# A change to a kernel

A Trainium2 kernel in raw Bass. Each change is traced through the code before it is run; then its result is given, and at the end why.

## The kernel

This version passes the check below. Parts that the changes do not touch are left out, as marked.

~~~python
import math
from contextlib import ExitStack
import concourse.bass as bass
from concourse import mybir
ALU = mybir.AluOpType
ACT = mybir.ActivationFunctionType
F32 = mybir.dt.float32
F16 = mybir.dt.float16
BF16 = mybir.dt.bfloat16
I32 = mybir.dt.int32
U32 = mybir.dt.uint32
AX = mybir.AxisListType
ds = bass.ds
P = 128
N = 6250
D = 256
E = 100000
NT = -(-N // P)
NP = NT * P
LAST = N - (NT - 1) * P
TS = 7
NS = NT // TS
SS = TS * P
HALVES = ((0, 4), (4, 3))
EPS = 1e-5
HEADS0, DH0 = 8, 64
ET = 784
CT = 4
# ... lines 29 to 31 left out
W = 128
HEAD = 4
RING = 5
HOTS = 4
LOADS = 7
AGG_WORDS = HOTS * CT * W + RING * CT * D
HI = NP // P
DT = 13
ND = DT * P
FIRST = 392
BN = 8
# ... lines 43 to 51 left out
def edge_groups():
    def mean_below(n):
        return E * math.sqrt(n / N)
    def tiles(n, g):
# ... lines 56 to 67 left out
RBLOCKS = -(-ROWS // P)
# ... lines 69 to 92 left out
MT = 2 * MP
# ... lines 94 to 102 left out
    def __init__(self, engine, sem, turn=0, per_turn=0, start=0):
        self.engine, self.sem, self.base, self.k = engine, sem, turn * per_turn + start, 0
    def done(self, instruction):
        instruction.then_inc(self.sem, 1)
        self.k += 1
        return instruction
# ... lines 109 to 114 left out
        self.sem, self.base = sem, 0
# ... lines 116 to 119 left out
class Carver:
    def __init__(self, region, words):
        self.region, self.words, self.at = region, words, 0
    def take(self, shape, dtype=F32):
        n = 1
        for s in shape:
            n *= s
        size = {F32: 4, I32: 4, U32: 4, BF16: 2, F16: 2}[dtype]
        words = -(-n * size // 4)
        assert self.at + words <= self.words, (self.at, words, self.words)
        view = self.region[:, self.at:self.at + words]
        self.at += words
        if dtype is not F32:
            view = view.bitcast(dtype)
        if len(shape) == 2:
            view = view.rearrange("p (a b) -> p a b", b=shape[1])
        elif len(shape) == 3:
            view = view.rearrange("p (a b c) -> p a b c", b=shape[1], c=shape[2])
        elif len(shape) == 4:
            view = view.rearrange("p (a b c d) -> p a b c d", b=shape[1], c=shape[2], d=shape[3])
        return view
class Core:
    def __init__(self, nc, ctx, inputs, out):
        self.nc, self.ctx, self.inp, self.out = nc, ctx, inputs, out
        def dram(name, shape, dtype=F32):
            return nc.dram_tensor(name, shape, dtype, kind="Internal").ap()
        self.turned = dram("turned_weights", (P, NBLOCKS * P))
        self.xn_tab = dram("xn_table", (NP, 2 * D), F16)
        self.h_tab = dram("h_table", (NP, 2 * D), F16)
        self.xn3_tab = dram("xn3_table", (NP, D))
# ... lines 150 to 161 left out
        self.x1_tab = dram("x1_table", (NP, D))
        self.x2_tab = dram("x2_table", (NP, D))
        self.xnT = self.sb("xnT", [P, 2, NP], F32)
        self.agg = self.sb("agg", [P, 3, NP], F32)
# ... lines 166 to 169 left out
        self.iota = self.sb("iota", [P, W], F32)
        self.src = self.sb("src_i", [P, ET], I32)
        self.dloc = self.sb("dloc", [P, ET + CT], F32)
# ... lines 173 to 177 left out
        self.dis = self.sb("dis_node", [P, NT], F32)
        self.m0 = self.sb("m0", [P, 2, D], F32)
        self.idx = self.sb("index_columns", [P, CT], I32)
        self.w_rest = self.sb("slow_weights_rest", [P, CT], F32)
        self.w_now = self.sb("slow_weights_now", [P, 3, CT], BF16)
# ... lines 183 to 188 stand in the diff
        rows_tail = Carver(self.agg.rearrange("p a b -> p (a b)"), 3 * NP - ET)
        rows_tail.at = 3 * NP - ET - 3 * ROWS
# ... lines 191 to 193 left out
        self.early_parts = self.sb("early_weight_lists", [P, 2, EARLY_ROWS, 2], F32)
        self.h16 = self.xnT.rearrange("p a b -> p (a b)").bitcast(F16).rearrange("p (t d) -> p t d", d=2 * D)
        self.x_all = self.scr[:, SCR - NT * D:SCR].rearrange("p (t d) -> p t d", d=D)
# ... lines 197 to 202 stand in the diff
        self.node_of = slots.take([MT], I32)
        self.result_at = self.sb("result_row_of_node", [P, 2, NT], I32)
        self.pair_expert = self.sb("expert_of_tile_pair", [P, MP], I32)
        self.bd64 = self.sb("diagonal_blocks64", [P, P], F32)
        self.bd32 = self.sb("diagonal_blocks32", [P, P], F32)
# ... lines 208 to 215 left out
    def sb(self, name, shape, dtype):
        return self.ctx.enter_context(self.nc.sbuf_tensor(name, shape, dtype))
    def kept_sem(self, name):
        return self.ctx.enter_context(self.nc.semaphore(name))
    def sem(self, name):
        sem = self.nc.alloc_semaphore(name=name)
        self.phase_sems.append(sem)
        return sem
# ... lines 224 to 236 left out
    def columns(self, name):
        at, n = COLUMNS_AT[name]
        return self.cols[:, at:at + n]
# ... lines 240 to 265 left out
class WeightTurning:
    GROUPS = NBLOCKS // 4
    BANKS = (4, 5, 6)
# ... lines 269 to 278 left out
        for name, r0, rows, cols in TURNED:
# ... lines 280 to 295 left out
    def tensor(self, pe):
        c = self.c
        pe.wait_ge(c.constants.sem, c.constants.at(16 * self.n_loads))
        for q in range(self.GROUPS + 1):
            bank = self.BANKS[q % len(self.BANKS)]
# ... lines 301 to 308 left out
    def scalar(self, a):
        c = self.c
        for q in range(self.GROUPS + 1):
            bank = self.BANKS[q % len(self.BANKS)]
            a.wait_ge(self.turned, q + 1)
            if q < self.GROUPS:
                a.activation(self.flat[:, q * 512:(q + 1) * 512], c.psum[:, bank, :], ACT.Copy).then_inc(self.copied, 1)
            else:
                a.activation(c.cols[:], c.psum[:, bank, 0:NCOL], ACT.Copy)
def prepare_edges(c):
    nc = c.nc
    part = Carver(c.agg.rearrange("p a b -> p (a b)"), 2 * NP)
    rows = ET // RB
# ... lines 322 to 332 left out
    dst_i, high, splits = part.take([ET], I32), part.take([ET]), c.sem("destinations_split")
# ... lines 334 to 337 left out
    vec, root, turn, most = c.sem("edges_vec"), c.sem("edges_root"), c.sem("edges_turned"), c.sem("edges_most")
    n_dst = (RB - 1) * RP * P
    with nc.Block() as block:
# ... lines 341 to 376 left out
        def _(v):
            v.memset(dst_r[0:RP, RB - 1, :], N).then_inc(fill, 1)
            v.memset(src_r[0:RP, RB - 1, :], 0).then_inc(fill, 1)
            v.memset(att_r[0:RP, RB - 1, :], 0.0).then_inc(fill, 1)
            v.memset(c.x_all[:, NT - 1, :], 0.0).then_inc(fill, 1)
# ... lines 382 to 387 stand in the diff
            step.done(v.tensor_copy(lists[0:RP, 0, :], dst_r[0:RP].rearrange("p b j -> p (b j)")))
            step.wait()
# ... lines 390 to 401 left out
            split.wait()
            split.done(v.tensor_single_scalar(dst_i, dst_i, 7, ALU.arith_shift_right))
            split.wait()
            split.done(v.tensor_copy(c.dst_high, dst_i))
            split.done(v.tensor_copy(high, dst_i))
            split.wait()
# ... lines 408 to 455 left out
class Dense:
# ... lines 457 to 483 left out
    def places(self, t):
# ... lines 485 to 537 left out
    def tensor(self, pe, t):
        c = self.c
        if t < self.nb:
            for r in BANK_ROWS[t]:
# ... lines 542 to 547 left out
                pe.matmul(c.psum[:, 5 + t % 2, at:at + wide * HI], self.place_hot[:, n % self.ring, :],
                          self.code_hot[:, n % self.ring, 0:wide * HI], start=(k == 0), stop=(k == count - 1),
                          skip_group_check=True).then_inc(self.rows_used, 1)
# ... lines 551 to 569 left out
class WeightedDense(Dense):
# ... lines 571 to 578 left out
    def bank(self, t):
# ... lines 580 to 584 left out
        part, j = {"code": (0, 0), "low": (0, 1), "weight": (1, 0), "ratio": (1, 1)}[what]
# ... lines 586 to 625 left out
    def tensor(self, pe, t):
        c = self.c
        if t < self.nb:
            for r in BANK_ROWS[t]:
# ... lines 630 to 637 left out
                pe.matmul(out, self.place_hot[:, u, 0, :], self.code_hot[:, u, 0:wide * HI], start=(k == 0), stop=False,
                          skip_group_check=True)
# ... lines 640 to 644 left out
        if 0 <= tile < self.dt and q >= 0:
# ... lines 646 to 649 left out
            for h in range(HI * q // self.SLICES, HI * (q + 1) // self.SLICES):
                pe.matmul(c.psum[:, 7, :], self.adjacency[:, tile % 2, h, :], self.x16[:, h, :], start=(h == 0), stop=False,
                          skip_group_check=True)
# ... lines 653 to 655 left out
class StoredDense:
# ... lines 657 to 674 left out
    def bank(self, tile):
# ... lines 676 to 678 left out
    def load(self, a, tile):
        a.dma_start(self.adjacency[:, tile % 2, :, :].rearrange("p h n -> p (h n)"), self.c.adjacency_tab[tile]
                    ).then_inc(self.loaded[tile % 2], 16)
# ... lines 682 to 691 left out
    def vector(self, v, t):
# ... lines 693 to 700 left out
        if tile is not None:
# ... lines 702 to 704 left out
            v.tensor_copy(c.small1[:], self.bank(tile)[:, 0:D]).then_inc(self.halves, 1)
            v.wait_ge(self.halves, tile * 2 + 1)
            v.tensor_tensor(c.small1[:], c.small1[:], self.bank(tile)[:, D:2 * D], ALU.add).then_inc(self.halves, 1)
# ... lines 708 to 726 left out
class Side:
    turn, steps, tiles = 2, 0, NT
# ... lines 729 to 736 left out
    def sync_first(self, sp):
        pass
# ... lines 739 to 745 stand in the diff
    hot_ready, summed, added = S("onehot_ready"), S("chunk_summed"), S("window_added")
    idx_ready, begun, now_ready = S("indices_ready"), c.passed, S("slow_destinations_ready")
# ... lines 748 to 753 stand in the diff
    flag = c.flag_i[0:1, 0:1]
    side = side or Side()
    n_chunks = NC - start
    n_parts = 6 if "weight" in slots else 0
    unset_cleared = c.sem("unset_sums_cleared") if unset is not None else None
    class Values:
        def __init__(self, way):
            self.at = dict(c.agg_at[way])
        def hot(self, n):
# ... lines 763 to 771 left out
        def parts(self, n):
# ... lines 773 to 775 left out
    fast, slow = Values("fast"), Values("slow")
    def products(pe, b, u, hot_b, weight):
# ... lines 778 to 790 stand in the diff
        window = acc[:, :, ds(first, W)]
        if split:
            return v.scalar_tensor_tensor(window, bank[b], 1.0 / XS, window, ALU.mult, ALU.add)
        return v.tensor_tensor(window, window, bank[b], ALU.add)
    n_steps = side.tiles * side.turn + side.steps
# ... lines 796 to 812 left out
    with nc.Block() as block:
        @block.vector
        def _(v):
            v.sem_inc(added, 2)
            is_slow = v.value_load(flag, min_val=0, max_val=1)
# ... lines 818 to 830 stand in the diff
                        dense.vector(v, t)
                if dense and dense.loads:
                    v.wait_ge(dense.loaded, 16)
                dense_turns(0)
                for k in range(hots - 1):
# ... lines 836 to 852 left out
            with v.Else():
                side_alone(v, side.vector)
                if unset is not None:
                    v.memset(unset, 0.0).then_inc(unset_cleared, 1)
                    v.wait_ge(unset_cleared, 1)
                with v.Fori(0, NC) as ch:
                    v.wait_ge(summed, slow.summed(ch * NT))
                    if "weight" in slots:
                        def part_ready(n):
                            return slow.parts(ch * n_parts + n)
                        v.tensor_scalar(c.w_rest[:], c.w[:, ds(ch * CT, CT)], XS, None, ALU.mult).then_inc(parts_ready, 1)
# ... lines 864 to 870 left out
                    v.tensor_copy(c.idx[:], c.src[:, ds(ch * CT, CT)]).then_inc(idx_ready, 1)
# ... lines 872 to 875 left out
                    with v.Fori(0, NT) as win:
# ... lines 877 to 880 left out
                        v.wait_ge(hot_ready, slow.hot(n + 1))
                        v.tensor_scalar(c.dst_now[:], c.dst_now[:], float(-W), None, ALU.add).then_inc(now_ready, 1)
                        v.wait_ge(summed, slow.summed(n + 1))
                        v.wait_ge(added, slow.added(n))
                        add_window(v, win * W, 0).then_inc(added, 1)
        @block.tensor
        def _(pe):
            pe.sem_inc(summed, HEAD)
# ... lines 889 to 893 left out
            with pe.If(is_slow < 1):
                for k in range(n_chunks):
# ... lines 896 to 901 left out
                    products(pe, k % 2, k % ring, k % hots,
                             lambda t: parts[:, :, k * CT + t]).then_inc(summed, 1)
                    for step in side_steps(k):
                        side.tensor(pe, *step)
            with pe.Else():
                side_alone(pe, side.tensor)
                with pe.Fori(0, NC) as ch:
                    with pe.Fori(0, NT) as win:
                        pe.wait_ge(hot_ready, slow.hot(ch * NT + win + 1))
# ... lines 911 to 916 left out
        def _(g):
# ... lines 918 to 929 left out
            with g.Else():
                with g.Fori(0, NC) as ch:
                    g.wait_ge(idx_ready, slow.idx(ch + 1))
                    g.sem_inc(begun, 1)
# ... lines 934 to 954 left out
    for way, counts in c.agg_at.items():
# ... lines 956 to 962 left out
        for u in range(ring):
            turns = len(range(u, n_chunks, ring)) if way == "fast" else NC if u == 0 else 0
            counts[f"rows_landed{u}"] += 16 * CT * turns
BT = 14
BLOCKS = ET // BT // NS
def count_degrees(c):
# ... lines 969 to 977 stand in the diff
    vec, root, turned, copied = c.sem("norm1_vec"), c.sem("norm1_root"), c.sem("norm1_turned"), c.sem("norm1_copied")
    PER = 5
    MIDDLE = NS // 2
    counts = c.psum[0:NT, 7, 0:P]
# ... lines 982 to 990 stand in the diff
        def _(v):
            with v.Fori(0, NS) as s:
                step = Chain(v, vec, s, PER)
                for n in range(BLOCKS):
# ... lines 995 to 1000 left out
                    if n == 1:
                        step.wait()
                        v.sem_inc(c.passed, 1)
# ... lines 1004 to 1019 left out
        def _(a):
            def step(s):
                a.wait_ge(vec, s * PER + 3)
                a.activation(rstd, rstd, ACT.Sqrt).then_inc(root, 1)
                a.wait_ge(vec, s * PER + PER)
# ... lines 1025 to 1032 left out
            weights.scalar(a)
            with a.Fori(MIDDLE, NS) as s:
                step(s)
        @block.tensor
# ... lines 1037 to 1048 stand in the diff
                        pe.wait_ge(copied, s)
                        for k in range(2):
                            for t in range(TS):
# ... lines 1052 to 1084 left out
def list_edges(c):
    nc = c.nc
    part = Carver(c.agg.rearrange("p a b -> p (a b)"), 3 * NP - ET - 3 * ROWS)
    counts, countsT, node = part.take([P])[0:NT, :], part.take([NT]), part.take([NT])
    pairs = []
# ... lines 1090 to 1109 left out
    made, vec, turned, loaded, stored = (c.sem("list_constants"), c.sem("list_vec"), c.sem("list_turned"),
# ... lines 1111 to 1126 left out
    with nc.Block() as block:
# ... lines 1128 to 1139 left out
        def _(v):
# ... lines 1141 to 1172 left out
            width = RBLOCKS * P
# ... lines 1174 to 1219 left out
        def _(pe):
# ... lines 1221 to 1223 left out
            for j in range(RBLOCKS):
                n = sizes[j]
                out = c.psum[0:n, 6, j:j + 1]
                pe.matmul(out, c.row_shift[0:1, j * P:j * P + n], c.ones[0:1, 0:1], start=True, stop=False,
                          skip_group_check=True)
                mine = [q for q in pairs if q[0] == j]
                for q in mine:
                    lhs = c.ones[:, 0:n] if q[2] is None else mask[:, q[2], 0:n]
                    last = pe.matmul(out, lhs, countsT[:, q[1]:q[1] + 1], start=False, stop=(q is mine[-1]),
                                     skip_group_check=True)
# ... lines 1234 to 1260 left out
def scale_by_degrees(c):
    nc = c.nc
    SHIFT = 14
    part = Carver(c.scr, SCR - (NT + SHIFT) * D)
# ... lines 1265 to 1268 left out
    stored, high, low = c.moves.sem, c.sem("xn_high_part"), c.sem("xn_low_part")
    by_tile = c.dis_row.rearrange("a (t n) -> (a t) n", n=P)
    table = c.xn_tab.rearrange("(t p) d -> p t d", p=P)
# ... lines 1272 to 1316 left out
KV_FIRST = 24
class KeysAndValues(Side):
# ... lines 1319 to 1324 left out
        self.c, self.first_tile, self.tiles = c, first_tile, tiles
# ... lines 1326 to 1328 left out
        self.vec, self.act, self.dots = c.sem(name + "_vec"), c.sem(name + "_act"), c.sem(name + "_dots_done")
        self.both = c.psum[:, 2:4, :].rearrange("p a b -> p (a b)").rearrange("p (g d) -> p g d", d=DH0)
        self.sums = c.psum[:, 4, :]
    def load(self, sp, i):
        spilled = self.c.xnT_tab.rearrange("p (k n) -> p k n", k=2)
        sp.dma_start(self.tile, spilled[:, :, ds((i + self.first_tile) * P, P)]).then_inc(self.tile_ready, 16)
# ... lines 1335 to 1344 left out
    def tensor(self, pe, i, u, new, old):
# ... lines 1346 to 1348 left out
        if old:
            pe.wait_ge(self.vec, i * self.VEC)
            pe.wait_ge(self.act, i * self.ACTS)
            for q in range(PAIRS):
                ins = pe.matmul(self.sums[:, q * P:(q + 1) * P], self.kv.rearrange(flat)[:, 512 + q * P:512 + (q + 1) * P],
                                self.kv.rearrange(flat)[:, q * P:(q + 1) * P], start=False, stop=not new,
                                skip_group_check=True)
# ... lines 1356 to 1403 left out
    def sync(self, sp):
        with sp.Fori(1, self.tiles) as i:
            sp.wait_ge(self.tile_low, i)
            self.load(sp, i)
# ... lines 1408 to 1414 stand in the diff
    sq, kv = room.take([G, DH0]), room.take([G, DH0])
    wkv16, tile16 = room.take([2, 2, 2 * HEADS0 * DH0], F16), room.take([2, 2, P], F16)
    var, means, roots = room.take([G]), room.take([2 * G]), room.take([HEADS0])
    tail = Carver(c.scr, SCR)
# ... lines 1419 to 1425 left out
    side = KeysAndValues(c, "kv1", 0, KV_FIRST, wkv16, tile, tile16, sq, kv, var, roots)
    with c.nc.Block() as block:
# ... lines 1428 to 1435 left out
        def _(v):
# ... lines 1437 to 1439 left out
            v.wait_ge(centred, 1)
            v.scalar_tensor_tensor(heads, means.unsqueeze(2).broadcast_to([P, 2 * G, DH0]), -1.0 / DH0, heads,
# ... lines 1442 to 1447 stand in the diff
        def _(a):
            a.wait_ge(centred, 2)
            a.activation(wkv16[:, 0, :, :], wkv, ACT.Copy, scale=WS).then_inc(centred, 1)
# ... lines 1451 to 1457 stand in the diff
        @block.sync
        def _(sp):
# ... lines 1460 to 1469 left out
    part = Carver(c.scr, SCR)
# ... lines 1471 to 1473 left out
    vec, pe_done, added = c.sem("fold0_vec"), c.sem("fold0_products"), c.sem("fold0_sums_added")
# ... lines 1475 to 1508 left out
def first_conv(c):
    nc = c.nc
    part = Carver(c.scr, SCR)
# ... lines 1512 to 1514 left out
    rstd, scale, bias = part.take([H1]), part.take([H1]), part.take([H1])
    h1r = part.take([2, H1, 512])
    rows, rows16 = part.take([2, 4, D]), c.h16
    words = c.xnT.rearrange("p a b -> p (a b)")
    loaded, ready, kept = c.constants.sem, c.sem("conv1_h1_ready"), c.sem("conv1_h1_kept")
    def columns(s, h):
        t0, nt = HALVES[h]
        return ds(s * SS + t0 * P, nt * P)
    def tiles_of(s, h):
        t0, nt = HALVES[h]
        return ds(s * TS + t0, nt)
    def h1_kept(s, h, pair):
        t0, nt = HALVES[h]
# ... lines 1528 to 1577 left out
    vec, root = c.sem("conv1_bn_vec"), c.sem("conv1_bn_root")
    relu, tiles = c.sem("conv1_relu_done"), c.sem("conv1_rows_ready")
    scaled, turned, copied = c.sem("conv1_rows_scaled"), c.sem("conv1_rows_turned"), c.sem("conv1_agg_copied")
    high, low = c.sem("conv1_rows_high"), c.sem("conv1_rows_low")
    stored = [c.sem(f"conv1_stored{h}") for h in range(2)]
# ... lines 1583 to 1588 left out
    with nc.Block() as block:
# ... lines 1590 to 1627 left out
        def _(a):
            a.wait_ge(vec, H1 + 1)
            a.activation(rstd, rstd, ACT.Sqrt).then_inc(root, 1)
# ... lines 1631 to 1635 left out
            def unit(s, h, former, first):
                nt, u = HALVES[h][1], s * 2 + h
                if not first:
                    a.wait_ge(tiles, u - 1)
# ... lines 1640 to 1647 left out
        def _(pe):
            def node_rows(s, h, first):
# ... lines 1650 to 1658 left out
                last.then_inc(tiles, 1)
# ... lines 1660 to 1683 left out
        def _(sp):
            with sp.Fori(0, NS) as s:
                for h, (t0, nt) in enumerate(HALVES):
                    sp.wait_ge(low, s * 2 + h + 1)
                    sp.dma_start(c.h_tab[columns(s, h), :].rearrange("(t p) d -> p t d", p=P),
                                 rows16[:, tiles_of(s, h), :]).then_inc(stored[h], 16)
            for q in stored:
                sp.wait_ge(q, 16 * NS)
    c.constants.end(32)
# ... lines 1693 to 1699 stand in the diff
    sq, kv = part.take([G, DH0]), part.take([G, DH0])
    wkv16, tile, tile16 = part.take([2, 2, 2 * HEADS0 * DH0], F16), part.take([2, P]), part.take([2, 2, P], F16)
    var, roots = part.take([G]), part.take([HEADS0])
    side = KeysAndValues(c, "kv2", KV_FIRST, NT - KV_FIRST, wkv16, tile, tile16, sq, kv, var, roots)
    rest = rows.rearrange("p a b c -> p (a b c)")[:, 0:2 * (ET - FIRST)].bitcast(F32)
    dis_all = c.scr[:, SCR - NP:]
    done, split = c.constants.sem, c.sem("weights_split")
    with nc.Block() as block:
# ... lines 1708 to 1714 left out
        def _(a):
            a.wait_ge(side.tile_ready, 16)
            side.split_high(a)
        @block.vector
        def _(v):
            v.tensor_scalar(rest, c.w[:, FIRST:ET], XS, None, ALU.mult).then_inc(split, 1)
            for n in range(3):
                v.wait_ge(split, 2 * n + 1)
                v.tensor_copy(parts[:, n, :], rest).then_inc(split, 1)
                if n < 2:
                    v.wait_ge(split, 2 * n + 2)
                    v.tensor_tensor(rest, rest, parts[:, n, :], ALU.subtract).then_inc(split, 1)
# ... lines 1727 to 1733 stand in the diff
            sp.dma_start(dis_all, c.dis_row.partition_broadcast(P)).then_inc(done, 16)
            sp.dma_start(c.wsum_parts, c.agg[0:3, 2, :]).then_inc(done, 16)
# ... lines 1736 to 1742 left out
def first_layer_sum(c):
    nc = c.nc
    part = Carver(c.scr, SCR)
    pre = part.take([2, 2, 512])
    xs = part.take([2, 2, 512])
    x_in = part.take([2, 4, D])
# ... lines 1749 to 1755 left out
    st, mo, rstd = part.take([2, 4, 6]), part.take([2, 4, 2]), part.take([2, 4])
# ... lines 1757 to 1759 left out
    x1_psum, x1_ready, vec, root = c.sem("sum_x1_products"), c.sem("sum_x1_ready"), c.sem("sum_vec"), c.sem("sum_root")
# ... lines 1761 to 1763 left out
    stored = [c.sem(f"sum_stored{h}") for h in range(2)]
# ... lines 1765 to 1775 left out
    with nc.Block() as block:
        @block.sync
        def _(sp):
            sp.dma_start(wg[:], c.inp["L0_ffn_Wg"].rearrange("(k p) e -> p k e", p=P)).then_inc(loaded, 16)
            sp.dma_start(bg, c.inp["L0_ffn_bg"].unsqueeze(0).partition_broadcast(P)).then_inc(loaded, 16)
            sp.dma_start(bout, c.inp["L0_mix_bout"].unsqueeze(0).partition_broadcast(P)).then_inc(loaded, 16)
            def load(s, h):
                t0, nt = HALVES[h]
                if not (isinstance(s, int) and s == 0):
                    sp.wait_ge(x1_ready, unit(s, h) - 1)
                if isinstance(s, int) and s == NS - 1 and h == 1:
                    full = nt - 1
                    r0 = (NS - 1) * SS + t0 * P
                    sp.dma_start(x_in[:, h, 0:full, :], c.inp["x"][r0:r0 + full * P, :].rearrange("(t p) d -> p t d", p=P)
                                 ).then_inc(x_in_ready[h], 16)
                    sp.dma_start(x_in[0:LAST, h, full, :], c.inp["x"][r0 + full * P:N, :]).then_inc(x_in_ready[h], 16)
                else:
                    sp.dma_start(x_in[:, h, 0:nt, :],
                                 c.inp["x"][ds(s * SS + t0 * P, nt * P), :].rearrange("(t p) d -> p t d", p=P)
                                 ).then_inc(x_in_ready[h], 16)
# ... lines 1796 to 1984 left out
    part = Carver(c.scr, SCR)
# ... lines 1986 to 2002 left out
    const, vec, pe_done = c.sem("route_const"), c.sem("route_vec"), c.sem("route_counts")
# ... lines 2004 to 2090 left out
    part = Carver(c.scr, SCR)
    part.at = EXPERTS * HM * D
    part.words = SCR - 4 * NT - MT
# ... lines 2094 to 2102 left out
    numbered, hot, used = c.sem("nodes_numbered"), c.sem("slot_hots_made"), c.sem("slot_hots_used")
    high = c.sem("weights_high")
    table = c.psum[:, 2, 0:MT]
# ... lines 2106 to 2143 left out
class ThirdLists:
    BANKS = DT3 * BPT
# ... lines 2146 to 2155 left out
        room = Carver(c.agg[:, 0, ND3:], NP - ND3)
        self.by_place = room.take([ROWS3, BN])
        after = Carver(self.by_place.rearrange("p a b -> p (a b)"), ROWS3 * BN)
        self.high16, self.rest = after.take([ROWS3], F16), after.take([ROWS3])
        room = Carver(c.agg[:, 1, ND3:], NP - ND3)
# ... lines 2161 to 2210 left out
    def vector(self, v, q):
# ... lines 2212 to 2217 left out
        parts = (slice(0, half), slice(half, ROWS3))
# ... lines 2219 to 2229 left out
        if n in (2, 3):
# ... lines 2231 to 2233 left out
            shape = [P, rows.stop - rows.start, BN]
# ... lines 2235 to 2277 left out
def experts(c):
    nc = c.nc
    part = Carver(c.scr, SCR)
    part.at, part.words = EXPERTS * HM * D, SCR - 4 * NT - MT
# ... lines 2282 to 2294 left out
    stored = [c.sem(f"moe_stored{b}") for b in range(2)]
# ... lines 2296 to 2306 left out
    with nc.Block() as block:
# ... lines 2308 to 2354 left out
        def _(v):
# ... lines 2356 to 2368 left out
            def y_rows(q, e):
                v.wait_ge(y_ready, q + 1)
                if q >= 2:
                    v.wait_ge(stored[q % 2], q // 2 * 16)
# ... lines 2373 to 2434 left out
                    turn_x(q + 2)
    c.constants.end(16)
# ... lines 2437 to 2453 stand in the diff
    UNITS = [(s, h) for s in range(NS) for h in range(2)]
    def buffer(s, h):
        return s % 2 * 2 + h
    def columns(s, h):
        t0, nt = HALVES[h]
        return slice(s * SS + t0 * P, s * SS + (t0 + nt) * P)
# ... lines 2460 to 2478 stand in the diff
        def _(g):
            g.iota(c.iota_wide, pattern=[[1, BN * HI]], base=0, channel_multiplier=0, allow_small_or_imprecise_dtypes=True)
            for s, h in UNITS:
                t0, nt = HALVES[h]
                if s >= 2:
                    g.wait_ge(vec, ((s - 2) * 2 + h) * PER + 2)
                for n in range(2):
                    for t in range(nt):
                        at = s * TS + t0 + t
                        g.indirect_dma_start(out=y[:, buffer(s, h), n, t, :], out_offset=None, in_=c.slot_y,
                                             in_offset=bass.IndirectOffsetOnAxis(ap=c.result_at[:, n, at:at + 1], axis=0)
                                             ).then_inc(y_in[buffer(s, h)], 16)
        @block.vector
        def _(v):
            def low_part(s, h):
# ... lines 2494 to 2496 left out
                v.scalar_tensor_tensor(tiles16[:, :, D:2 * D], xn3[:, h, 0:nt, :], XS, tiles16[:, :, 0:D],
                                       ALU.mult, ALU.subtract).then_inc(low_ready, 1)
            def unit(s, h, former):
# ... lines 2500 to 2513 stand in the diff
                for t in range(nt):
                    ins = v.bn_aggr(mo[:, h, t, :], st[:, h, t, :])
                chain.done(ins)
                chain.wait()
                chain.done(v.tensor_scalar(rstd[:, h, 0:nt], mo[:, h, 0:nt, 1], EPS, None, ALU.add))
                if former is not None:
                    low_part(*former)
                v.wait_ge(root, s * 2 + h + 1)
                chain.done(v.reciprocal(rstd[:, h, 0:nt], rstd[:, h, 0:nt]))
# ... lines 2523 to 2531 stand in the diff
                unit(s, h, UNITS[u - 1] if u else None)
            low_part(NS - 1, 1)
        @block.scalar
        def _(a):
            def spill(s, h):
                t0, nt = HALVES[h]
                a.wait_ge(copied, s * 2 + h + 1)
                a.dma_start(turned_tab[:, :, columns(s, h)], xn3T[:, h, :, 0:nt * P]).then_inc(spilled[h], 16)
            def unit(s, h, former):
# ... lines 2541 to 2543 left out
                a.wait_ge(vec, (s * 2 + h) * PER + 5)
                a.activation(rstd[:, h, 0:nt], rstd[:, h, 0:nt], ACT.Sqrt).then_inc(root, 1)
                a.wait_ge(vec, (s * 2 + h + 1) * PER)
# ... lines 2547 to 2558 left out
        def _(pe):
            for u, (s, h) in enumerate(UNITS):
                t0, nt = HALVES[h]
                pe.wait_ge(vec, (u + 1) * PER)
# ... lines 2563 to 2569 left out
def gather_third(c):
    part = Carver(c.scr, SCR)
    hot, rows_f = part.take([HOTS, CT, W]), part.take([RING3, CT, D])
    wk, tile, rows = c.m0, part.take([2, P]), part.take([D])
# ... lines 2574 to 2578 left out
    rows_ready, vec, act, sums_done = c.sem("k_rows_loaded"), c.sem("k_vec"), c.sem("k_exp_done"), c.sem("k_sums_done")
    z, sums, ksum = c.psum[:, 2, 0:D], c.psum[:, 3, :], c.psum[:, 4, 0:2]
    turned_tab = c.xnT_tab.rearrange("p (k n) -> p k n", k=2)
    PER = 2
# ... lines 2583 to 2587 left out
    class Keys(Side):
        turn, steps = 2, 2
        def first(self, pe):
            pe.matmul(sums, c.zeros[:], c.ones[:, 0:1].broadcast_to([P, 512]), start=True, stop=False,
                      skip_group_check=True)
            pe.matmul(ksum, c.zeros[:], c.ones[:, 0:2], start=True, stop=False, skip_group_check=True)
        def tensor(self, pe, i, u, new, old):
            if u == 0 and new:
                pe.wait_ge(tile_ready, i * 16 + 16)
                if old:
                    pe.wait_ge(vec, i * PER)
# ... lines 2599 to 2635 left out
    dense = WeightedDense(c, "conv3", c.h16, adjacency, adjacency_low, c.list_parts, place_hot, code_hot,
                          NC - FIRST3 // CT, HOTR3)
    aggregate(c, c.xn3_tab, hot, rows_f, split=False, weighted=True, slots=(0, 1), side=Keys(), dense=dense,
              start=FIRST3 // CT, unset=c.agg[:, 0:2, 0:ND3])
# ... lines 2640 to 2643 left out
    part = Carver(c.scr, SCR)
# ... lines 2645 to 2647 left out
    loaded, vec, pe_done = c.constants.sem, c.sem("fold1_vec"), c.sem("fold1_products")
# ... lines 2649 to 2690 left out
def second_layer_sum(c):
    nc = c.nc
    part = Carver(c.scr, SCR)
# ... lines 2694 to 2697 left out
    y, x2 = part.take([2, 4, D]), part.take([2, 4, D])
# ... lines 2699 to 2701 left out
    st, mo, rstd = part.take([2, 4, 6]), part.take([2, 4, 2]), part.take([2, 4])
# ... lines 2703 to 2709 left out
    vec, root, turned, copied = c.sem("last_vec"), c.sem("last_root"), c.sem("last_turned"), c.sem("last_copied")
# ... lines 2711 to 2714 left out
    PER = 11
# ... lines 2716 to 2719 left out
    def columns(s, h):
        t0, nt = HALVES[h]
        return ds(s * SS + t0 * P, nt * P)
# ... lines 2723 to 2730 left out
    with nc.Block() as block:
        @block.sync
        def _(sp):
# ... lines 2734 to 2739 left out
            def load(s, h, first):
                t0, nt = HALVES[h]
                if not first:
                    sp.wait_ge(moved, s * 4 - 3 + 2 * h)
                    sp.wait_ge(turned, s * 2 - 1 + h)
                for rows, table in ((y, c.xn3_tab), (x2, c.x2_tab)):
                    sp.dma_start(rows[:, h, 0:nt, :], table[columns(s, h), :].rearrange("(t p) d -> p t d", p=P)
                                 ).then_inc(rows_in[h], 16)
# ... lines 2748 to 3065 left out
        self.parts = part.take([2, 6 * D * 2], F16)
# ... lines 3067 to 3088 left out
    part = Carver(c.scr, SCR)
# ... lines 3090 to 3105 left out
    top, code, weight = part.take([NT]), part.take([NT]), [part.take([NT]), part.take([NT])]
# ... lines 3107 to 3109 left out
    cleared, vec, act = c.sem("last_weights_cleared"), c.sem("gates_vec"), c.sem("gates_exp")
# ... lines 3111 to 3206 left out
    part = Carver(c.scr, SCR)
    part.at = w.end
# ... lines 3209 to 3213 left out
    rows = part.take([2, 4, D])
# ... lines 3215 to 3220 left out
    stored = [c.sem(f"out_stored{h}") for h in range(2)]
# ... lines 3222 to 3229 left out
    def columns(s, h):
        t0, nt = HALVES[h]
        return ds(s * SS + t0 * P, nt * P)
# ... lines 3233 to 3416 left out
~~~

## The check

Each version is built for the chip and then run in the instruction-level simulator with its race detector on. The run must end, and the outputs must be finite and agree with the reference within bounds. A version can fail by a data race, a semaphore race, a deadlock, NaN or inf, wrong values, a read of memory that it has not written, or a refusal by the build. The simulator fills memory that was never written with NaN and refuses most reads of bytes that still belong to an earlier tile. The race detector takes semaphore waits and drains, with what follows from them, as order. Queue order serves between TensorE's matmuls and transposes, except in the row-tile case below; on another engine it does not order a compute instruction's write after an earlier compute instruction's read, whatever the distance. It also counts as data races, when nothing orders them, two engines on one PSUM bank and 32-partition quadrant, reads included; two matmuls from different row tiles of one tiling mode into one bank and quadrant; and two Pool instructions in which different Q7 cores both read or both write the same 16 partitions, the cores being counted from each operand's start partition. A wait on an engine's compute instruction covers its earlier compute instructions. Most reads of SBUF or PSUM bytes last written under another tensor's name are refused, padding included.

## Change 1, to the kernel above

~~~diff
--- before.py
+++ after.py
@@ -183,6 +183,7 @@
         self.dst_now = self.sb("slow_destinations_now", [P, CT], F32)
         self.ones16 = self.sb("ones16", [P, P], BF16)
         self.iota16 = self.sb("iota16", [P, W], BF16)
+        self.iota_pairs = self.sb("iota_pairs", [P, W, 2], BF16)
         tail = Carver(self.agg.rearrange("p a b -> p (a b)"), 3 * NP)
         tail.at = 3 * NP - ET
         self.dst_high, self.dst_low = tail.take([ET], BF16), tail.take([ET], BF16)
@@ -197,6 +198,7 @@
         self.cols = self.sb("feature_columns", [P, NCOL], F32)
         self.scores = self.sb("expert_scores", [P, NT, EXPERTS], F32)
         self.iota_wide = self.scores.rearrange("p a b -> p (a b)")[:, 0:BN * HI // 2].bitcast(F16)
+        self.dst16 = self.scores.rearrange("p a b -> p (a b)")[:, BN * HI // 2:BN * HI // 2 + (ET - FIRST) // 2].bitcast(BF16)
         slots = Carver(self.scr, SCR)
         slots.at = SCR - 4 * NT - MT
         self.slot_tile, self.slot_row = slots.take([2, NT]), slots.take([2, NT])
@@ -382,6 +384,7 @@
             v.memset(c.zeros[:], 0.0)
             v.memset(c.ones16[:], 1.0)
             v.tensor_copy(c.iota16[:], c.iota[:])
+            v.tensor_copy(c.iota_pairs[:], c.iota[:].unsqueeze(2).broadcast_to([P, W, 2]))
             step, split = Chain(v, vec), Chain(v, splits)
             v.wait_ge(loaded, c.constants.at(9 * 16))
             step.done(v.tensor_tensor(att_r[0:RP], att_r[0:RP], att_r[0:RP], ALU.mult))
@@ -739,7 +742,7 @@
     def sync(self, sp):
         pass
 def aggregate(c, table, hot, rows, split=True, weighted=False, slots=(), parts=None, side=None, dense=None, start=0,
-              unset=None):
+              unset=None, paired=False):
     nc = c.nc
     iota = c.iota16 if split else c.iota
     S = c.agg_sem
@@ -748,6 +751,8 @@
     parts_ready = S("slow_weights_ready")
     landed = [S(f"rows_landed{u}") for u in range(RING)]
     ring, hots = rows.shape[1], hot.shape[1]
+    def hot_tile(b, t):
+        return hot[:, b, t // 2, :, t % 2] if split else hot[:, b, t, :]
     nslot = len(slots)
     acc = c.agg[:, 0:nslot, :]
     bank = [c.psum[:, b, 0:nslot * W].rearrange("p (s w) -> p s w", w=W) for b in range(2)]
@@ -778,13 +783,13 @@
         for s, what in enumerate(slots):
             if what == "weight":
                 for t in range(CT):
-                    last = pe.matmul(bank[b][0:3, s, :], weight(t), hot[:, hot_b, t, :], start=(t == 0), stop=(t == CT - 1))
+                    last = pe.matmul(bank[b][0:3, s, :], weight(t), hot_tile(hot_b, t), start=(t == 0), stop=(t == CT - 1))
                 continue
             pieces = 2 if split else 1
             for t in range(CT):
                 for n in range(pieces):
                     lhs = rows[:, u, t, n * D + what * P:n * D + (what + 1) * P]
-                    last = pe.matmul(bank[b][:, s, :], lhs, hot[:, hot_b, t, :], start=(t == 0 and n == 0),
+                    last = pe.matmul(bank[b][:, s, :], lhs, hot_tile(hot_b, t), start=(t == 0 and n == 0),
                                      stop=(t == CT - 1 and n == pieces - 1))
         return last
     def add_window(v, first, b):
@@ -818,13 +823,19 @@
             def onehots(b, dst, weight):
                 for t in range(CT):
                     if weighted:
-                        last = v.tensor_scalar(hot[:, b, t, :], iota[:], dst(t), weight(t), ALU.is_equal, ALU.mult)
+                        last = v.tensor_scalar(hot_tile(b, t), iota[:], dst(t), weight(t), ALU.is_equal, ALU.mult)
                     else:
-                        last = v.tensor_scalar(hot[:, b, t, :], iota[:], dst(t), None, ALU.is_equal)
+                        last = v.tensor_scalar(hot_tile(b, t), iota[:], dst(t), None, ALU.is_equal)
                 last.then_inc(hot_ready, 1)
             with v.If(is_slow < 1):
                 def chunk_onehots(k):
                     at = (start + k) * CT
+                    if paired:
+                        shape = [P, CT // 2, W, 2]
+                        two = c.dst16[:, k * CT:(k + 1) * CT].rearrange("p (a b) -> p a b", b=2)
+                        v.tensor_tensor(hot[:, k % hots, :, :, :], c.iota_pairs[:].unsqueeze(1).broadcast_to(shape),
+                                        two.unsqueeze(2).broadcast_to(shape), ALU.is_equal).then_inc(hot_ready, 1)
+                        return
                     onehots(k % hots, lambda t: c.dloc[:, at + t:at + t + 1], lambda t: c.w[:, at + t:at + t + 1])
                 def dense_turns(k):
                     for t in dense.turns(k) if dense else ():
@@ -969,9 +980,12 @@
     nc = c.nc
     words = c.agg.rearrange("p a b -> p (a b)")
     weights = WeightTurning(c, words)
+    HOT4 = 4
     part = Carver(words, 3 * NP - ET - 3 * ROWS)
     part.at = NBLOCKS * P + P
-    tiles, places = part.take([2, BT, NT], BF16), part.take([2, BT, P], BF16)
+    tiles, places = part.take([HOT4, BT // 2, NT * 2], BF16), part.take([HOT4, BT // 2, P * 2], BF16)
+    tiles, places = [m.rearrange("p u a (n b) -> p u a n b", b=2) for m in (tiles, places)]
+    pairs = c.iota_pairs[:]
     xn = part.take([TS, D])
     st, mo, rstd = part.take([TS, 6]), part.take([TS, 2]), part.take([TS])
     hot, used = c.sem("count_onehots"), c.sem("onehots_used")
@@ -982,9 +996,10 @@
     def onehots(v, s, n):
         v.wait_ge(used, s * BLOCKS + n)
         for out, dst, width in ((tiles, c.dst_high, NT), (places, c.dst_low, P)):
-            last = v.tensor_tensor(out[:, n % 2, :, :], c.iota16[:, 0:width].unsqueeze(1).broadcast_to([P, BT, width]),
-                                   dst[:, ds((s * BLOCKS + n) * BT, BT)].unsqueeze(2).broadcast_to([P, BT, width]),
-                                   ALU.is_equal)
+            shape = [P, BT // 2, width, 2]
+            two = dst[:, ds((s * BLOCKS + n) * BT, BT)].rearrange("p (a b) -> p a b", b=2)
+            last = v.tensor_tensor(out[:, n % HOT4, :, :, :], pairs[:, 0:width, :].unsqueeze(1).broadcast_to(shape),
+                                   two.unsqueeze(2).broadcast_to(shape), ALU.is_equal)
         last.then_inc(hot, 1)
     with nc.Block() as block:
         @block.vector
@@ -1037,12 +1052,13 @@
         def _(pe):
             pe.matmul(counts, c.zeros[:, 0:NT], c.zeros[:], start=True, stop=False, skip_group_check=True
                       ).then_inc(used, 1)
+            pe.sem_inc(used, HOT4 - 2)
             def step(s):
                 for n in range(BLOCKS):
                     pe.wait_ge(hot, s * BLOCKS + n + 1)
                     for t in range(BT):
-                        last = pe.matmul(counts, tiles[:, n % 2, t, :], places[:, n % 2, t, :], start=False, stop=False,
-                                         skip_group_check=True)
+                        last = pe.matmul(counts, tiles[:, n % HOT4, t // 2, :, t % 2], places[:, n % HOT4, t // 2, :, t % 2],
+                                         start=False, stop=False, skip_group_check=True)
                     last.then_inc(used, 1)
                     if n == 4:
                         pe.wait_ge(vec, s * PER + PER)
@@ -1408,7 +1424,7 @@
         sp.wait_ge(self.tile_ready, 16 * self.tiles)
 def gather_first(c):
     room = Carver(c.xnT.rearrange("p a b -> p (a b)"), 2 * NP)
-    hot, rows = room.take([HOTS, CT, W], F16), room.take([RING, CT, 2 * D], F16)
+    hot, rows = room.take([HOTS, CT // 2, W, 2], F16), room.take([RING, CT, 2 * D], F16)
     wkv = room.take([2, 2 * HEADS0 * DH0])
     room.at -= 2 * 2 * HEADS0 * DH0
     G = 2 * HEADS0
@@ -1442,6 +1458,7 @@
                                    ALU.mult, ALU.add).then_inc(centred, 1)
             v.wait_ge(centred, 3)
             v.scalar_tensor_tensor(wkv16[:, 1, :, :], wkv, WS, wkv16[:, 0, :, :], ALU.mult, ALU.subtract).then_inc(centred, 1)
+            v.tensor_copy(c.dst16, c.dloc[:, FIRST:ET])
             v.wait_ge(side.tile_high, 1)
             side.split_low(v)
         @block.scalar
@@ -1451,7 +1468,7 @@
             a.wait_ge(side.tile_ready, 16)
             side.split_high(a)
     dense = Dense(c, "conv1", x16, adjacency, lists, place_hot, code_hot, NC - FIRST // CT, HOTR, keeps=True)
-    aggregate(c, c.xn_tab, hot, rows, slots=(0, 1), side=side, dense=dense, start=FIRST // CT)
+    aggregate(c, c.xn_tab, hot, rows, slots=(0, 1), side=side, dense=dense, start=FIRST // CT, paired=True)
     c.constants.end(16)
     dis_loaded = c.sem("conv1_dis_loaded")
     with c.nc.Block() as block:
@@ -1693,7 +1710,7 @@
 def gather_second(c):
     nc = c.nc
     part = Carver(c.scr, SCR)
-    hot, rows = part.take([HOTS - 1, CT, W], F16), part.take([RING - 1, CT, 2 * D], F16)
+    hot, rows = part.take([HOTS - 1, CT // 2, W, 2], F16), part.take([RING - 1, CT, 2 * D], F16)
     parts = part.take([3, ET - FIRST], BF16)
     adjacency = part.take([2, HI, P], F16)
     G = 2 * HEADS0
@@ -1727,7 +1744,7 @@
             v.wait_ge(side.tile_high, 1)
             side.split_low(v)
     dense = StoredDense(c, "conv2", c.h16, adjacency, NC - FIRST // CT)
-    aggregate(c, c.h_tab, hot, rows, slots=(0, 1, "weight"), parts=parts, side=side, dense=dense, start=FIRST // CT)
+    aggregate(c, c.h_tab, hot, rows, slots=(0, 1, "weight"), parts=parts, side=side, dense=dense, start=FIRST // CT, paired=True)
     with nc.Block() as block:
         @block.sync
         def _(sp):
@@ -2437,17 +2454,17 @@
 def second_norm(c):
     nc = c.nc
     part = Carver(c.scr, SCR)
-    x2, xn3 = part.take([2, 4, D]), part.take([2, 4, D])
+    x2, xn3 = part.take([4, 4, D]), part.take([2, 4, D])
     y = part.take([4, 2, 4 * D]).rearrange("p b n (t d) -> p b n t d", d=D)
-    xn3T = part.take([2, 2, 512])
+    xn3T = Carver(c.agg[:, 2, :], NP).take([2, 2, 512])
     st, mo, rstd = part.take([2, 4, 6]), part.take([2, 4, 2]), part.take([2, 4])
     rows16 = c.h16
-    x_in = [c.sem(f"norm3_x1_loaded{h}") for h in range(2)]
+    x_in = [c.sem(f"norm3_x1_loaded{b}") for b in range(4)]
     y_in = [c.sem(f"norm3_results_landed{b}") for b in range(4)]
     vec, root, moments = c.sem("norm3_vec"), c.sem("norm3_root"), c.passed
     turned, copied = c.sem("norm3_turned"), c.sem("norm3_copied")
     high_ready, low_ready = c.sem("norm3_rows_high"), c.sem("norm3_rows_low")
-    stored = [c.sem(f"norm3_stored{h}") for h in range(2)]
+    stored = [c.sem(f"norm3_stored{b}") for b in range(4)]
     spilled = [c.sem(f"norm3_spilled{h}") for h in range(2)]
     turned_tab = c.xnT_tab.rearrange("p (k n) -> p k n", k=2)
     PER = 7
@@ -2460,19 +2477,24 @@
     with nc.Block() as block:
         @block.sync
         def _(sp):
-            for s in range(NS):
-                for h, (t0, nt) in enumerate(HALVES):
-                    if s:
-                        sp.wait_ge(stored[h], s * 32)
-                    sp.dma_start(x2[:, h, 0:nt, :], c.x1_tab[columns(s, h), :].rearrange("(t p) d -> p t d", p=P)
-                                 ).then_inc(x_in[h], 16)
-                for h, (t0, nt) in enumerate(HALVES):
-                    sp.wait_ge(vec, (s * 2 + h + 1) * PER)
-                    for table, rows in ((c.x2_tab, x2), (c.xn3_tab, xn3)):
-                        sp.dma_start(table[columns(s, h), :].rearrange("(t p) d -> p t d", p=P),
-                                     rows[:, h, 0:nt, :]).then_inc(stored[h], 16)
-            for q in stored:
-                sp.wait_ge(q, 32 * NS)
+            def load(u):
+                s, h = UNITS[u]
+                b, nt = buffer(s, h), HALVES[h][1]
+                if u >= 4:
+                    sp.wait_ge(stored[b], s // 2 * 32)
+                sp.dma_start(x2[:, b, 0:nt, :], c.x1_tab[columns(s, h), :].rearrange("(t p) d -> p t d", p=P)
+                             ).then_inc(x_in[b], 16)
+            for u in range(4):
+                load(u)
+            for u, (s, h) in enumerate(UNITS):
+                b, nt = buffer(s, h), HALVES[h][1]
+                sp.wait_ge(vec, (u + 1) * PER)
+                for table, rows in ((c.x2_tab, x2[:, b, 0:nt, :]), (c.xn3_tab, xn3[:, h, 0:nt, :])):
+                    sp.dma_start(table[columns(s, h), :].rearrange("(t p) d -> p t d", p=P), rows).then_inc(stored[b], 16)
+                if u >= 1 and u + 3 < len(UNITS):
+                    load(u + 3)
+            for b in range(4):
+                sp.wait_ge(stored[b], 32 * len([s for s, h in UNITS if buffer(s, h) == b]))
             for q in spilled:
                 sp.wait_ge(q, 16 * NS)
         @block.gpsimd
@@ -2500,14 +2522,14 @@
                 t0, nt = HALVES[h]
                 b = buffer(s, h)
                 chain = Chain(v, vec, s, 2 * PER, h * PER)
-                v.wait_ge(x_in[h], s * 16 + 16)
+                v.wait_ge(x_in[b], s // 2 * 16 + 16)
                 v.wait_ge(y_in[b], (s // 2 + 1) * (2 * nt * 16))
-                chain.done(v.tensor_tensor(x2[:, h, 0:nt, :], x2[:, h, 0:nt, :], y[:, b, 0, 0:nt, :], ALU.add))
+                chain.done(v.tensor_tensor(x2[:, b, 0:nt, :], x2[:, b, 0:nt, :], y[:, b, 0, 0:nt, :], ALU.add))
                 chain.wait()
-                chain.done(v.tensor_tensor(x2[:, h, 0:nt, :], x2[:, h, 0:nt, :], y[:, b, 1, 0:nt, :], ALU.add))
+                chain.done(v.tensor_tensor(x2[:, b, 0:nt, :], x2[:, b, 0:nt, :], y[:, b, 1, 0:nt, :], ALU.add))
                 chain.wait()
                 for t in range(nt):
-                    ins = v.bn_stats(st[:, h, t, :], x2[:, h, t, :])
+                    ins = v.bn_stats(st[:, h, t, :], x2[:, b, t, :])
                 chain.done(ins)
                 chain.wait()
                 v.sem_inc(moments, 1)
@@ -2523,9 +2545,9 @@
                 chain.wait()
                 if s:
                     v.wait_ge(turned, s * 2 - 1 + h)
-                    v.wait_ge(stored[h], s * 32)
+                    v.wait_ge(stored[buffer(s - 1, h)], ((s - 1) // 2 + 1) * 32)
                 for t in range(nt):
-                    ins = v.tensor_scalar(xn3[:, h, t, :], x2[:, h, t, :], mo[:, h, t, 0:1], rstd[:, h, t:t + 1],
+                    ins = v.tensor_scalar(xn3[:, h, t, :], x2[:, b, t, :], mo[:, h, t, 0:1], rstd[:, h, t:t + 1],
                                           ALU.subtract, ALU.mult)
                 chain.done(ins)
             for u, (s, h) in enumerate(UNITS):
~~~

### Trace

1. Hunks in order.
 - A new SBUF tensor `iota_pairs` [P,128,2] BF16, 512 bytes per partition.
 - A view `dst16` in the second part of `scores`.
 - `prepare_edges` fills `iota_pairs`.
 - `aggregate` gains `paired` and `hot_tile`; the matmuls, `onehots` and `chunk_onehots` change indices.
 - The degree/norm phase gets four one-hot slots in pair layout, a new one-hot instruction, `pe.sem_inc(used, HOT4 - 2)` and new matmul indices.
 - `gather_first` and `gather_second` reshape `hot`; the first also writes `dst16`. Both pass `paired=True`.
 - `second_norm`: `x2` has four buffers, `xn3T` moves to `agg[:, 2, :]`, `x_in` and `stored` become four semaphores each, and the sync stream and vector waits change.

2. `iota_pairs` is written by `v.tensor_copy(c.iota_pairs[:], c.iota[:].unsqueeze(2).broadcast_to([P, W, 2]))`, next to the copy that makes `iota16` from the same source. Neither carries an increment. Is the first reader ordered? It sits in a later `nc.Block`, as do the readers of `iota16`, so the block end separates them. Values 0 to 127 are exact in BF16.

3. `dst16`: HI = 49 and BN = 8, so it starts at word 196 of `scores` and is (784-392)//2 = 196 words long, ending at 392. `scores` has 49*EXPERTS words; EXPERTS is on a left-out line, and 8 gives exactly 392. `iota_wide` occupies words 0:196, so the two are disjoint. The write is `v.tensor_copy(c.dst16, c.dloc[:, FIRST:ET])` in the block before `aggregate`, with matching shape [P,392]. The readers come in later blocks. No printed line between `gather_first` and `gather_second` writes `scores`; the second `iota_wide` fill comes in `second_norm`, after both.

4. Could BF16 rounding create a false match? Window-local places 0 to 127 are exact, and integers are exact through 256. Larger magnitudes round to at least 256, and negatives remain negative, so equality with 0..127 is unchanged. The slow way still uses `dst_now` in fp32 through `onehots`.

5. Index of the paired chunk: FIRST//CT = 98 and NC = 784/4 = 196, so there are 98 chunks. For k = 0 the old columns were 392..395; `dst16[:, 0:4]` is the copy of them. For k = 50: old 592..595, new 200..203, which is 592-392. For k = 97: new 388..391, the last four. Element [a, w, b] compares w with destination 2a+b. `hot_tile(b, t)` reads `hot[:, b, t // 2, :, t % 2]`, so t = 3 reads a = 1, b = 1. The layouts agree. One `hot_ready` increment per chunk remains, as with `last.then_inc`.

6. Is the four-dimensional operand legal? `two.unsqueeze(2).broadcast_to` has free steps (2, 0, 1) with counts (2, 128, 2): three free dimensions. The Trainium skill's page on DVE scalar operands and state gives the tensor_tensor layout as three 3-D patterns, and the SBUF page counts partitions separately. The output is contiguous, and `iota_pairs` has an outer step of 0 and a contiguous run of 256. All three are in SBUF from partition 0. `gather_third` has `split=False`, retains its [HOTS, CT, W] shape and takes the other arm of `hot_tile`. `Carver.take` accepts four dimensions, and the word counts of `hot` do not change. `hots = hot.shape[1]` is still HOTS or HOTS-1.

7. Degree phase shapes: BLOCKS = 784/14/7 = 8. `tiles` takes 4*7*98/2 = 1372 words and `places` 4*7*256/2 = 3584, growing 2478 together. The total depends on NBLOCKS and ROWS, which are left out, so it cannot be formed. The carver still ends below the `rows_tail` area. The strided matmul reads `tiles[:, n % HOT4, t // 2, :, t % 2]` have step 2 along the partition, which an element step allows.

8. Slot counts: for global block m = 8s+n, vector waits `used >= m` and writes slot m % 4. PE gives 1 (zero matmul) + 2 (`sem_inc`), then 1 per block. m = 0..3 need at most 3, all credit. m = 4 needs 4, meaning block 0 has been consumed, which is the prior user of slot 0. m = 30 needs 30 = 3+27, so blocks 0..26 are done; the prior user of slot 2 is block 26. m = 55 needs blocks 0..51; prior user 51. As 8 is divisible by 4, n % 4 equals m % 4 across `s`.

9. Could the `sem_inc` reach the semaphore before the zero matmul's increment? The PSUM page warns that a sequencer instruction does not wait for completion. Then value 1 or 2 may come from either. Those waits guard only slots 1 and 2, which have no earlier reader in the block; value 4 needs all three credits whatever their order. Both come from PE, so a report that waits 1 and 2 can be met by different increments rests on how the detector orders one engine's increments. That remains a small doubt.

10. `second_norm` loads: the buffer is s%2*2+h = u%4. Loads 0..3 go first. At u = 1, after store 1, `load(4)` waits `stored[0] >= 32`, both stores of unit 0. At u = 6, `load(9)` (s = 4, b = 1) waits 64: units 1 and 5. At u = 10, `load(13)` (s = 6, b = 1) waits 96: units 1, 5 and 9. u+3 stops at 13, so every unit is loaded once. Store u waits `vec >= (u+1)*7`, needing load u, which has already been issued: no cycle.

11. Vector waits: unit 4 waits `x_in[0] >= 32`, its second load; the next load on that semaphore follows this unit's own stores. `xn3[:, h]` is rewritten in unit (s,h) after `stored[buffer(s - 1, h)] >= ((s - 1) // 2 + 1) * 32`. s = 1: 32 for unit (0,h). s = 6: buffer of s = 5, (2+1)*32 = 96, its third unit. Both DMAs of a pair are counted in full, so sharing the semaphore leaves no early pass. The final waits are 128 for buffers 0 and 1 and 96 for 2 and 3.

12. Reload of `x2`: its last vector readers are the `tensor_scalar` instructions ending at PER, which the store waits for, and the store is waited for by the load. Space: old 2048+2048+8192+2048 = 14336 words; new 4096+2048+8192 = 14336, equal.

13. `xn3T` takes words 0..2047 of `agg[:, 2, :]`. Does live data lie there? `c.agg[0:3, 2, :]` was sent to `wsum_parts` in `gather_second`. Printed `ThirdLists` rooms are in rows 0 and 1, conv3's `slots` and `unset` are rows 0 and 1, and the list area ends at the far tail of row 2. Left-out lines 2161 to 2210 could use more; nothing printed does. The bytes stay under the name `agg`, and the copy writes each tile before `spill` reads it after `copied`.

14. Weighing: no printed access is unordered or misindexed. The riskiest new access is the four-slot one-hot overwrite in the degree phase, closed by `v.wait_ge(used, s * BLOCKS + n)` with three credits. Residual risks are unseen sizes, residents of row 2 of `agg`, and the treatment of `sem_inc`. The forecast is that the version passes.

Verdict before the run: it passes the check (chance of passing: 77 in 100).

### Result

The version failed with a semaphore race.

~~~text
SemaphoreRace: DVE (I-54400) waits for semaphore $116 onehots_used >= 1, which can be met by PE (I-651) (incremented it to 1) and also by PE (I-652) (incremented it to 3): on hardware the wait may pass after either.
~~~

## Trying a fix

Step 9 already found this. I-651 is the zero matmul's `.then_inc(used, 1)`, raising `onehots_used` to 1; I-652 is `pe.sem_inc(used, HOT4 - 2)`, raising it to 3. Vector's wait for 1 sees two unordered increments, so the credit must be issued first.

~~~diff
--- before.py
+++ after.py
@@ -1051,7 +1051,7 @@
         @block.tensor
         def _(pe):
+            pe.sem_inc(used, HOT4 - 2)
             pe.matmul(counts, c.zeros[:, 0:NT], c.zeros[:], start=True, stop=False, skip_group_check=True
                       ).then_inc(used, 1)
-            pe.sem_inc(used, HOT4 - 2)
             def step(s):
                 for n in range(BLOCKS):
~~~

The sequencer credit now raises `used` to 2 before the matmul is dispatched. Waits for 1 and 2 count that credit, and the matmul's increment to 3 follows it. Totals stay at three, so slot reuse still waits for its reader. `aggregate` likewise starts with `pe.sem_inc(summed, HEAD)`. No space or data order changes. A later fault in `second_norm` or in left-out residents of `agg` remains possible, but is less likely than a pass. Chance of passing: 84 in 100.

The patched version passed the check.

The run confirms that issuing the three credits in the other order satisfies the check; the patched version was not run on a chip. The patch cures the fault: the wait for 1 can now be met only by `pe.sem_inc(used, HOT4 - 2)`, since the matmul is issued after it. The credit did not have to be issued first: a wait on PE for the matmul's increment, placed before the `sem_inc`, would by the rule below also order the two; that form was not run. It gives up no overlap and no part of the change, and the total of three credits stays. No other printed place shows the slip.

## Why change 1 failed

An increment that a wait does not count, but that could meet the wait in place of a counted one, is safe only if it is ordered after that wait or after the increments that the wait counted; that is the checker's rule. PE's program order alone does not give that order when the bare `sem_inc` follows the matmul, as the Trainium skill's PSUM page shows: a sequencer instruction's increment may fire while an earlier matmul is still in flight. Before the change the zero matmul's own increment was the only credit ahead of the blocks, so nothing could overtake it.

On a chip the early pass looks harmless. Waits 1, 2 and 3 guard first writes to slots 1, 2 and 3, which no earlier matmul of this phase reads, and the zero matmul reads only `c.zeros`. The wait for 4 needs all three credits plus block 0's increment in either order. No chip run is shown.

The trace in hindsight. Step 9 went wrong in its weighing. It saw that "value 1 or 2 may come from either", and then left this as "a small doubt" resting on how the detector orders one engine's increments. The check's text already lists a semaphore race as a failure apart from a data race, so harmless slots do not excuse the wait. Step 9 also counted the wait for 2 as one that either increment can meet; the matmul's single credit cannot reach 2, so only the wait for 1 can be met by either alone. Step 14 is right that the three credits close the one-hot overwrite as a data hazard, but its forecast of a pass left the semaphore race out.

Step 8's slot arithmetic holds: block m waits for m, and from m = 4 that requires block m-4. The patched version leaves that count as it was.

To carry over. When slot credits are added by a bare `sem_inc` beside an engine instruction's own increment on the same semaphore, check whether any wait value can be reached by either first. A `sem_inc` issued after the engine instruction, with no wait or explicit drain between them, does not wait for its completion, and a harmless early pass is still refused; issuing the `sem_inc` first puts the two in order.
